# A change to a kernel

A Trainium2 kernel in Tile. Each change is traced through the code before it is run; then its result is given, and at the end why.

## The inputs

From the reference program:

~~~python
kernel_name = 'mk_adj_preln_d1_adj_768_0c56ca'
def setup_inputs(seed: int = 0):
    np.random.seed(seed)
    _w = jnp.asarray
    def _rec_inputs():
        import jax
        import jax.numpy as jnp
        _gk = jax.random.key(seed)
        x = -0.0001538 + 1 * jax.random.normal(jax.random.fold_in(_gk, 1), (128, 128, 768), jnp.float32)
        _a = jax.random.bernoulli(jax.random.fold_in(_gk, 2), 0.125, (128, 128, 128))
        _af = _a.astype(jnp.float32)
        _af = _af * jax.random.uniform(jax.random.fold_in(_gk, 3), (128, 128, 128), jnp.float32, 0.05, 0.999992)
        adj = _af
        return x, adj
    x, adj = _rec_inputs()
    def _L0_gnn_setup():
        import jax, jax.numpy as jnp
        import numpy as np
        B, N, D, H = (8, 1024, 768, 12)
        HD = D // H
        def _split_heads(x):
            b, n, _ = x.shape
            return x.reshape(b, n, H, HD).transpose(0, 2, 1, 3)
        key = jax.random.key(seed)
        ks = jax.random.split(key, 10)
        input_graph = jax.random.normal(ks[0], (B, N, D), dtype=jnp.float32)
        u = jax.random.uniform(ks[1], (B, N, N), dtype=jnp.float32)
        keep = jax.random.uniform(ks[2], (B, N, N)) < 0.15
        adj = jnp.where(keep, u, 0.0)
        s = 1.0 / np.sqrt(D)
        Wq = jax.random.normal(ks[3], (D, D), dtype=jnp.float32) * s
        bq = jnp.zeros((D,), dtype=jnp.float32)
        Wk = jax.random.normal(ks[4], (D, D), dtype=jnp.float32) * s
        bk = jnp.zeros((D,), dtype=jnp.float32)
        Wv = jax.random.normal(ks[5], (D, D), dtype=jnp.float32) * s
        bv = jnp.zeros((D,), dtype=jnp.float32)
        beta = jnp.asarray(0.1, dtype=jnp.float32)
        return {'input_graph': input_graph, 'adj': adj, 'Wq': Wq, 'bq': bq, 'Wk': Wk, 'bk': bk, 'Wv': Wv, 'bv': bv, 'beta': beta}
    _L0_gnn_all = _L0_gnn_setup()
    _L0_gnn_in = {k: v for k, v in _L0_gnn_all.items() if k in ('Wq', 'bq', 'Wk', 'bk', 'Wv', 'bv', 'beta', )}
    del _L0_gnn_all
    return {
        "x": x,
        "adj": adj,
        "L0_gnn_Wq": _L0_gnn_in["Wq"],
        "L0_gnn_bq": _L0_gnn_in["bq"],
        "L0_gnn_Wk": _L0_gnn_in["Wk"],
        "L0_gnn_bk": _L0_gnn_in["bk"],
        "L0_gnn_Wv": _L0_gnn_in["Wv"],
        "L0_gnn_bv": _L0_gnn_in["bv"],
        "L0_gnn_beta": _L0_gnn_in["beta"],
    }
~~~

## The kernel

This version passes the check below. Parts that the changes do not touch are left out, as marked.

~~~python
import math
from collections import deque
from contextlib import ExitStack
import concourse.bass as bass
import concourse.tile as tile
from concourse import mybir
from concourse.masks import make_identity
from concourse._compat import with_exitstack
F32 = mybir.dt.float32
I32 = mybir.dt.int32
U8 = mybir.dt.uint8
AF = mybir.ActivationFunctionType
ALU = mybir.AluOpType
AX = mybir.AxisListType
P = 128
HEADS = 12
GRP = 4
EPS = 1e-5
MASKED = -9000000000000000.0
SCORE_CAP = 60.0
BIAS_CAP = 20.0
SUM_CAP = 1e15
# ... lines 23 to 46 left out
PRODUCTS = (
# ... lines 48 to 57 left out
    ("S0", "T0", "a", (((0, 2), 1),)),
    ("A01", "T13", "b", (((0, 1), 1),)),
    ("A02", "T1", "c", (((0, 0), 1),)),
    ("S5", "B22", "a", (((1, 2), 1),)),
    ("S11", "T11", "b", (((1, 1), 1),)),
)
SUMS_A = (
    ("S9", "A01", "A10", 1), ("S10", "A11", "A12", 1), ("S2", "A10", "A00", -1), ("S8", "A10", "A11", 1),
    ("S6", "S2", "A02", 1), ("S3", "A00", "A01", 1), ("S7", "A01", "S10", -1), ("S14", "S7", "A02", 1),
    ("S0", "A00", "A02", -1), ("S5", "A12", "S6", -1), ("S11", "A11", "A01", -1),
)
SUMS_B = (
    ("T9", "-B01", "B12", -1), ("T2", "B01", "B02", 1), ("T2", "T2", "B22", 1), ("T10", "B10", "B12", 1),
    ("T0", "B00", "B02", 1), ("T12", "-B00", "B12", -1), ("T6", "T0", "B22", 1), ("T7", "T10", "B21", -1),
    ("T1", "T6", "B20", 1), ("T1", "T1", "B21", -1), ("T4", "T10", "B20", -1), ("T11", "B11", "B12", 1),
# ... lines 73 to 86 stand in the diff
    nc = tc.nc
    B, N, D = x.shape
    HD = D // HEADS
    NC = D // P
    NG = B // GRP
    W = GRP * N
    H2 = W // 2
    VH = D // 2
    VE = HD + 1
    ISCALE = math.sqrt(HD)
    SQ = 32
    NB = P // SQ
    QD = D // NB
    assert N == P and 2 * HD == P and B % GRP == 0 and W == 512 and NC == 6 and GRP == 4
    const = ctx.enter_context(tc.tile_pool(name="const", bufs=1))
    work = ctx.enter_context(tc.tile_pool(name="work", bufs=4))
    stat = ctx.enter_context(tc.tile_pool(name="stat", bufs=4))
    dram = ctx.enter_context(tc.tile_pool(name="dram", bufs=1, space=bass.MemoryType.DRAM))
    psum = ctx.enter_context(tc.tile_pool(name="psum", bufs=1, space=bass.MemoryType.PSUM))
    pairs = deque(psum.tile([P, 2, W], F32, name=f"pair{i}") for i in range(4))
    take, give = pairs.popleft, pairs.append
    xg, xp, A, full, biasT, vt, qk = {}, {}, {}, {}, {}, {}, {}
# ... lines 109 to 113 left out
        if (G, r) in ((0, 0), (1, 1)):
# ... lines 115 to 121 left out
    def load_x(G, r):
        home_x(G, r)
        src = x[G * GRP + 2 * r:G * GRP + 2 * r + 2].rearrange("g (b i) (a f) -> a i (g b) f", i=SQ, a=NB)
        for a in range(NB):
            nc.sync.dma_start(xp[G, r][a * SQ:(a + 1) * SQ], src[a])
    home_x(0, 0)
    for g in range(2):
        t = xg[0, g]
        for h, engine in enumerate((nc.sync, nc.scalar)):
            rows = slice(h * HD, (h + 1) * HD)
            engine.dma_start(t[rows].rearrange("p b f -> p (b f)"), x[g, rows])
    spot = 2 * RAW + 2 * D
    ident = flat(spot, spot + P)
    make_identity(nc, ident)
    mean8 = flat(spot + P, spot + 2 * P).rearrange("p (a i) -> p a i", i=SQ)
    nhalf = const.tile([P, 1], F32, name="nhalf")
# ... lines 138 to 143 stand in the diff
    nc.gpsimd.memset(seen, 0.0)
    vring = [const.tile([P, 2 * GRP, VE], F32, name=f"v{i}") for i in range(6)]
    nv = [0]
    wt = {}
    rows_of = {}
    for name, w in (("q", wq), ("k", wk), ("v", wv)):
        rows_of[name] = w.rearrange("(a c j) n -> a j c n", a=NB, j=SQ)
    def load_cols(engine, t, name, at, chunks=slice(0, NC)):
        for a in range(NB):
            engine.dma_start(t[a * SQ:(a + 1) * SQ], rows_of[name][a][:, chunks, at:at + t.shape[-1]])
    def raw_qk(u, t, parts, engines=(nc.sync, nc.sync)):
        v = t.rearrange("p (c i j n) -> p c i j n", c=NC, i=2, j=3)
        for lo, hi in parts:
            for i, name in enumerate(("q", "k")):
# ... lines 158 to 175 left out
    sequence = [(sl, n) for sl in ("qk0", "v", "qk1") for n in ORDER[sl]]
    resident = {key: const.tile([P, 7, P], F32, name=f"res_{key[0]}_{key[1]}") for key in (sequence[at] for at in RESIDENT)}
# ... lines 178 to 180 left out
    def prepare(sl):
        def home(name):
# ... lines 183 to 185 left out
            return work.tile([P, 7, P], F32, tag="T", name=f"prep_{sl}_{n}", bufs=RING)
# ... lines 187 to 195 left out
        def sums(name):
            for out, a, b, sign in SUMS_B:
                if out == name:
                    if out not in made:
                        made[out] = home(out)
                    at = [quarters(made[q]) if q in made else wt[sl, q] for q in (a.strip("-"), b)]
                    sum_to(nc.vector, quarters(made[out]), at[0], a[0] == "-", at[1], sign)
        def finish(name):
            n = [i for i, p in enumerate(PRODUCTS) if p[1] == name][0]
# ... lines 205 to 207 left out
            else:
                t, b = home(name), wt[sl, name]
                for z, c, i in ((0, 0, 0), (3, 1, 0), (4, 1, 1)):
                    nc.scalar.copy(t[:, z], b[:, c, i])
                rest(n, t, b[:, 0, 0], b[:, 0, 1], b[:, 1, 1])
        steps = []
        for group in (("T9",), ("T12",), ("T2",), ("T11",), ("B01",), ("B12",), ("B21",), ("B22",), ("T0", "T6", "T1"),
                      ("T10", "T7", "T4", "T13")):
            for name in group:
                if name[0] == "T":
                    steps.append(lambda name=name: sums(name))
# ... lines 219 to 225 stand in the diff
            G, sl, n = ring[nt[0]]
            nt[0] += 1
            t = tz[G, sl, n] = work.tile([P, 7, P], F32, tag="T", name=f"T_{G}_{sl}_{n}", bufs=RING)
            nc.sync.dma_start(t, kept[sl, n])
    raw_qk(0, flat(0, RAW), ((0, 1),), (nc.sync, nc.scalar))
    raw_qk(0, flat(0, RAW), ((1, 2),))
    load_x(0, 1)
    raw_qk(0, flat(0, RAW), ((2, 3),))
    tables = const.tile([P, 1], F32, name="tables")
    loaded = nc.scalar.activation(tables, nhalf, AF.Relu)
# ... lines 236 to 249 stand in the diff
        return st[G].rearrange("p b (h m) -> p b h m", h=2)[:, lo:hi, :, n]
    def moments_1(G, lo, hi):
        n = hi - lo
        bank = pm[G, lo, "bank"] = take()
        pm[G, lo] = bank[:, 0, 0:4 * n].rearrange("p (s b h) -> p s b h", s=2, h=2)
# ... lines 255 to 257 left out
        mean = stat.tile([P, n], F32, tag="mean", name=f"mean_{G}_{lo}", bufs=1)
        nc.vector.tensor_reduce(mean, pm[G, lo][:, 0], AX.X, ALU.add)
        d = stat.tile([P, n, 2], F32, tag="dev", name=f"dev_{G}_{lo}", bufs=1)
        nc.vector.tensor_tensor(d, halves(G, lo, hi, 1), mean[:, :, None].to_broadcast([P, n, 2]), ALU.add)
        nc.vector.tensor_tensor(d, d, d, ALU.mult)
        nc.vector.scalar_tensor_tensor(d, halves(G, lo, hi, 2), 2.0 / QD, d, op0=ALU.mult, op1=ALU.add)
        return mean, d
    def moments_2(G, lo, hi, mean, d):
# ... lines 266 to 269 left out
        ve = stat.tile([P, n], F32, tag="ve", name=f"ve_{G}_{lo}", bufs=1)
        nc.vector.tensor_reduce(ve, pm[G, lo][:, 1], AX.X, ALU.add)
        give(pm[G, lo, "bank"])
        nc.vector.tensor_scalar(ve, ve, -1.0, EPS, op0=ALU.mult, op1=ALU.add)
        r = stat.tile([P, n], F32, tag="rstd", name=f"rstd_{G}_{lo}", bufs=1)
        nc.gpsimd.tensor_tensor(r, ve, nhalf.to_broadcast([P, n]), ALU.pow)
        t = stat.tile([P, n], F32, tag="shift", name=f"shift_{G}_{lo}", bufs=1)
        shifted = nc.gpsimd.tensor_tensor(t, mean, r, ALU.mult)
        for b in range(lo, hi):
# ... lines 279 to 295 stand in the diff
        nc.vector.tensor_scalar(ve, mv[:, :, 1], EPS, None, op0=ALU.add)
        mean = stat.tile([P, GRP], F32, tag="meanrow", name=f"meanrow_{G}", bufs=1)
        nc.vector.tensor_scalar(mean, mv[:, :, 0], -1.0, None, op0=ALU.mult)
        t = stat.tile([P, 2, GRP], F32, tag="row2", name=f"row2_{G}", bufs=1)
        nc.gpsimd.tensor_tensor(t[:, 0], ve, nhalf.to_broadcast([P, GRP]), ALU.pow)
        nc.gpsimd.tensor_tensor(t[:, 1], mean, t[:, 0], ALU.mult)
        to = stat.tile([P, NB, 2, GRP], F32, tag="block2", name=f"block2_{G}", bufs=1)
        turned = dram.tile([SQ, NB, 2 * GRP], F32, name=f"turned_{G}")
        later(lambda: nc.sync.dma_start(turned.rearrange("i b s -> b i s"), t.rearrange("p s g -> p (s g)")), 5)
        later(lambda: nc.sync.dma_start(to.rearrange("p b s g -> p (b s g)"),
                                        turned.rearrange("i b s -> i (b s)")[None].to_broadcast([NB, SQ, NB * 2 * GRP])), 8)
        for g in range(GRP):
            for b in range(NB):
                rstd[G, g * NB + b], shift[G, g * NB + b] = to[:, b, 0, g:g + 1], to[:, b, 1, g:g + 1]
    def norm(G, g, lo=0, hi=NB):
# ... lines 311 to 319 left out
    def to_hT(G, r, k):
# ... lines 321 to 323 left out
    def sum_acts(G, name):
        _, a, b, sign = [row for row in SUMS_A if row[0] == name][0]
        t = full[G, name] = sbig[:, SPOT.index(name)]
        nc.vector.tensor_tensor(t, full[G, a], full[G, b], ALU.add if sign > 0 else ALU.subtract)
    def inner(G, name):
        t = full[G, name]
        e = nc.gpsimd
        e.tensor_tensor(t[:, 4:6], t[:, 1:2].to_broadcast([P, 2, P]), t[:, 0:4:3], ALU.subtract)
        e.tensor_tensor(t[:, 6], t[:, 0], t[:, 5], ALU.subtract)
        e.tensor_tensor(t[:, 7], t[:, 2], t[:, 6], ALU.subtract)
    def load_adj(G):
        t = work.tile([P, GRP, NB, SQ], F32, tag="adj", name=f"adj_{G}", bufs=1)
        src = adj[G * GRP:(G + 1) * GRP].rearrange("g (b i) (a j) -> a i (g b) j", i=SQ, a=NB)
        for a in range(NB):
            nc.sync.dma_start(t[a * SQ:(a + 1) * SQ].rearrange("p g b j -> p (g b) j"), src[a])
# ... lines 339 to 357 stand in the diff
        while len(deferred) < slots:
            deferred.append([])
        deferred[slots - 1].append(f)
    def overdue():
        if deferred:
            for f in deferred.popleft():
                f()
# ... lines 365 to 373 stand in the diff
            return t[:, i, g * N:(g + 1) * N]
        return t[:, 3 + 2 * g + i, :]
# ... lines 376 to 382 stand in the diff
        p = banks[chain].rearrange("p i (z w) -> p (i z) w", w=P)
        a = full[G, an]
        streamed = (sl, n) not in resident
        b = tz.pop((G, sl, n)) if streamed else resident[sl, n]
        acts = [a[:, z] for z in (0, 6, 4, 2, 7, 3, 5)]
        for z in range(7):
            lhs, rhs = (acts[z], b[:, z]) if sl == "v" else (b[:, z], acts[z])
            for q in range(0, P, HD):
                nc.tensor.matmul(p[q:q + HD, z, :], lhs[:, q:q + HD], rhs, start=(first and z % 4 == 0),
                                 stop=True, skip_group_check=True)
            turn()
        if streamed:
            load_T()
        yield
        for (r, j), sign in uses:
            key = (G, sl, r, j)
            op = ALU.add if sign > 0 else ALU.subtract
            if key not in qk:
                left[key] = sum(k == (r, j) for q in PRODUCTS for k, _ in q[3])
                t = qk[key] = home_qk(*key, zones=True)
                if sl == "v":
                    bias = bv_b[:, j * 2 * P:(j + 1) * 2 * P].rearrange("p (i n) -> p i n", i=2)
                    added[G] = nc.vector.tensor_tensor(t[:, 0:7:6], bias, p[:, 0:7:6], op)
                    nc.scalar.activation(t[:, 1:6], p[:, 1:6], AF.Copy, scale=float(sign))
                else:
                    oc = j + 3 * int(sl[2])
                    nc.scalar.activation(t[:, 0], p[:, 0], AF.Identity, bias=bqk[:, 0, oc:oc + 1], scale=float(sign))
                    nc.scalar.activation(t[:, 1:6], p[:, 1:6], AF.Copy, scale=float(sign))
                    opened[0] = nc.scalar.activation(t[:, 6], p[:, 6], AF.Identity, bias=bqk[:, 2, oc:oc + 1],
                                                     scale=float(sign))
            else:
                t = qk[key]
                added[G] = nc.vector.tensor_tensor(t, t, p[:, 0:7], op)
            left[key] -= 1
            if not left[key]:
                later(lambda r=r, j=j: decode(G, sl, r, j))
        if n == mine[-1]:
            give(banks.pop(chain))
        yield
    def decode(G, sl, r, j, e=nc.gpsimd):
        t = qk[G, sl, r, j]
        def twice(z):
            return t[:, z:z + 1].to_broadcast([P, 2, P])
        if sl != "v":
            e.tensor_tensor(t[:, 1:4:2], t[:, 1:4:2], twice(0), ALU.add)
            e.tensor_tensor(t[:, 2:5:2], t[:, 2:5:2], twice(1), ALU.add)
            e.tensor_tensor(t[:, 4], t[:, 4], t[:, 6], ALU.add)
            e.tensor_tensor(t[:, 5:7], t[:, 5:7], twice(2), ALU.add)
# ... lines 431 to 434 left out
            return t[:, z].rearrange("p (h d) -> p h d", d=HD)
        e.tensor_tensor(v[:, 0:2, 0:HD], heads(0), heads(3), ALU.add)
        e.tensor_tensor(t[:, 1], t[:, 1], t[:, 0], ALU.add)
        e.tensor_tensor(t[:, 2:5:2], t[:, 2:5:2], twice(1), ALU.add)
        e.tensor_tensor(v[:, 2:4, 0:HD], heads(4), heads(6), ALU.add)
# ... lines 440 to 467 stand in the diff
        if G not in sums:
            sums[G] = stat.tile([P, 6, 2, 2, 4], F32, tag="sm", name=f"sm_{G}", bufs=1)
            weighed[G] = 0
        t = sums[G][:, oc]
        nc.vector.tensor_scalar(t[:, 0, 0:n], pa[:, :, :, HD], TINY, None, op0=ALU.max)
        nc.vector.reciprocal(t[:, 1, 0:n], t[:, 0, 0:n])
        weighed[G] += 1
        if weighed[G] == 6:
            last = G == NG - 1
            if last:
                nc.vector.tensor_reduce(seen[:, 2 * NG:2 * NG + 1], sums[G][:, 3:6, :, 0], AX.XYZ, ALU.max)
            nc.vector.tensor_reduce(seen[:, G:G + 1], sums[G][:, 0:3 if last else 6].rearrange(
                "p o i r b -> p (o i r b)"), AX.X, ALU.max)
# ... lines 481 to 515 stand in the diff
        g0 = G * GRP + 2 * r
        t = xo[G, oc, r] = work.tile([P, 2, P], F32, tag="xo", name=f"xo_{G}_{oc}_{r}", bufs=3)
        nc.sync.dma_start(t, x[g0:g0 + 2, :, oc * P:(oc + 1) * P].rearrange("g n d -> n g d"))
        ps = take()
        for g in range(2):
            keys, queries = (side(G, u, r, j, i, g) for i in (1, 0))
            for i in range(2):
                h = slice(i * HD, (i + 1) * HD)
                for k in range(0, N, HD):
                    nc.tensor.matmul(ps[k:k + HD, i, g * N:(g + 1) * N], keys[h, k:k + HD], queries[h],
                                     start=True, stop=True)
        e = es[G, oc, r] = work.tile([P, 2, 2, N], F32, tag="e", name=f"e_{G}_{oc}_{r}", bufs=3)
        bias = biasT[G][:, 2 * r:2 * r + 2, :].rearrange("p g n -> p (g n)")[:, None].to_broadcast([P, 2, H2])
        e2 = e.rearrange("p i g n -> p i (g n)")
        nc.vector.scalar_tensor_tensor(e2, ps[:, :, 0:H2], SCORE_CAP * ISCALE, bias, op0=ALU.min, op1=ALU.add)
# ... lines 531 to 537 stand in the diff
            for g in range(2):
                h = 2 * oc + i
                for q in range(0, P, HD):
                    nc.tensor.matmul(pa[q:q + HD, 2 * g + i, :], es[G, oc, r][:, i, g, q:q + HD],
                                     vt[G, "v", r, h // 4][:, 4 * g + h % 4, :], start=True, stop=True)
        t = xo[G, oc, r]
        g0 = G * GRP + 2 * r
        def send():
            nc.sync.dma_start(out[g0:g0 + 2, :, oc * P:(oc + 1) * P].rearrange("g n d -> n g d"), t)
        if not late:
            weigh(G, oc, pa[:, None], o[:, None])()
            give(bank)
            nc.vector.tensor_add(t, t, o.rearrange("p (b j) d -> p b (j d)", j=2))
            send()
            return
        at = NS + 8 * (oc - 3)
        m = stat.tile([P, 2, 4], F32, tag="smhalf", name=f"sm_{G}_{oc}_{r}", bufs=3)
        nc.vector.tensor_scalar(m[:, 0], pa[:, :, HD], TINY, None, op0=ALU.max)
        nc.vector.reciprocal(m[:, 1], m[:, 0])
        for b in range(2):
            nc.scalar.activation(o[:, b], pa[:, b, 0:HD], AF.Copy, scale=m[:, 1, b:b + 1])
        nc.vector.tensor_scalar(over[:, at:at + 4], pa[:, :, HD], SUM_CAP, None, op0=ALU.is_ge)
        nc.vector.tensor_scalar(over[:, at + 4:at + 8], pa[:, :, HD], 1.0 / SUM_CAP, None, op0=ALU.is_le)
        for b in range(2, 4):
            to = t[:, b // 2, (b % 2) * HD:(b % 2 + 1) * HD]
            nc.vector.scalar_tensor_tensor(to, pa[:, b, 0:HD], m[:, 1, b:b + 1], to, op0=ALU.mult, op1=ALU.add)
# ... lines 564 to 582 stand in the diff
        for r in rows:
            for j in range(3):
                row0 = last if (r, j) == (1, 0) and sl == "qk0" else row0
                bank = take()
                p = bank[:, :, 0:H2]
                parts = (slice(0, N), slice(N, H2)) if sl == "qk0" and r == j == 0 else (slice(0, H2),)
                for at, k in [(at, k) for at in parts for k in range(3)]:
                    a, b = A[G, f"A{r}{k}"], wt[sl, f"B{k}{j}"]
                    for i in range(2):
                        for c in range(2):
                            lhs, rhs = b[:, c, i], a[:, c, at]
                            if sl == "v":
                                lhs, rhs = a[:, c, i * N:(i + 1) * N], b[:, c].rearrange("p i n -> p (i n)")
                            for q in range(0, P, HD) if sl == "qk1" else (slice(0, P),):
# ... lines 597 to 608 left out
                    if k == 2:
                        if sl == "v":
                            t = vt[G, sl, r, j] = vring[nv[0] % len(vring)]
                            nv[0] += 1
                            bias = bv_b[:, j * 2 * P:(j + 1) * 2 * P].rearrange("p (h d) -> p h d", d=HD)
                            added[G] = nc.vector.tensor_tensor(
                                t.rearrange("p (g h) e -> p g h e", g=2)[:, :, :, 0:HD],
                                bias[:, None, :, :].to_broadcast([P, 2, 4, HD]),
                                p.rearrange("p g (h d) -> p g h d", d=HD), ALU.add)
                        else:
                            t = qk[G, sl, r, j] = home_qk(G, sl, r, j)
                            oc = j + 3 * int(sl[2])
# ... lines 621 to 631 stand in the diff
    raw_v()
    nc.sync.dma_start(bv_b, bv[None, :].to_broadcast([P, D]))
    turned[0, "raw"] = load_adj(0)
    first = {}
    def rows_1(g, h):
        t = xg[0, g].rearrange("p b f -> p (b f)")
        if not h:
            first["st", g] = stat.tile([P, 2, nc.vector.BN_STATS_DIM], F32, tag="strow_0", name=f"strow0_{g}", bufs=2)
        s = first["st", g]
        with ExitStack() as behind:
            if g:
                behind.enter_context(tc.issue_after(first[("ve", "dve")[h]].ins))
            nc.vector.bn_stats(s[:, h, :], t[:, h * VH:(h + 1) * VH])
        if not h:
            return None
        mv = stat.tile([P, nc.vector.BN_AGGR_DIM], F32, tag="mvrow_0", name=f"mvrow0_{g}", bufs=2)
# ... lines 648 to 653 left out
    def rows_2(g, mv, r):
        v = xg[0, g].rearrange("p b (c j) -> p c b j", c=NC)
        for k in range(3):
            if not k:
                first["rows", g] = work.tile([P, 3, 2, P], F32, tag="e", name=f"rows_{g}", bufs=3)
# ... lines 659 to 669 left out
            give(bank)
    warm = take()
    for n in range(WARM):
        nc.tensor.matmul(warm[:, 0, 0:P], ident, ident, start=True, stop=True)
    give(warm)
# ... lines 675 to 677 left out
    got = rows_1(1, 1)
    def second():
        rows_2(1, *got)
        bank = take()
        nc.tensor.transpose(bank[:, 0, 0:2 * NC], bqk_rows, ident[0:2 * NC, 0:2 * NC])
# ... lines 683 to 690 stand in the diff
        for v in vring:
            nc.gpsimd.memset(v[:, :, HD:VE], 1.0)
    def half(step):
        if step == 0:
            for g in range(2, GRP):
                stats(0, g)
        elif step == 1:
            first["got"] = moments_1(0, 2 * NB, 4 * NB)
        else:
            first["pool"] = moments_2(0, 2 * NB, 4 * NB, *first["got"])
            for g in range(2, GRP):
                norm(0, g)
            for k in range(3):
                first["dve"] = to_hT(0, 1, k)
# ... lines 705 to 713 left out
    def add_raw(G):
        turned[G, "raw"] = load_adj(G)
    todo, steps, mom = {}, {}, []
    def then(at, f, *args):
        todo.setdefault(at, []).append(lambda: f(*args))
    def bias(G, *at):
        def go():
            if G not in steps:
                steps[G] = bias_steps(G)
            next(steps[G], None)
# ... lines 724 to 743 stand in the diff
            if prep:
                prep.popleft()()
    then(0, behind_rows, half, 0)
    then(3, half, 1)
    then(4, half, 2)
    for r in range(2):
        then(5, load_x, 1, r)
    for n in range(5, 18):
        then(n, after, step, 2)
    plain_slice(0, "qk0", todo)
    ordered = ctx.enter_context(ExitStack())
    ordered.enter_context(tc.manual_schedule())
    todo.clear()
    for g in range(GRP):
        then(g, stats, 1, g)
        then(12 + g, norm, 1, g)
    then(5, lambda: raw_qk(1, flat(0, RAW), ((0, 3),)))
    then(5, lambda: prep.extend(prepare("qk1")))
    then(8, lambda: mom.extend(moments_1(1, 0, GRP * NB)))
    then(10, lambda: moments_2(1, 0, GRP * NB, *mom))
    for n in range(18):
        then(n, step, 2 - (n < 4))
    bias(0, 9, 11, 14, 16)
# ... lines 767 to 841 stand in the diff
        then((at, "post"), f, G, *args)
    slice_z(G, "qk1", todo)
    while deferred:
        overdue()
    scores_half(G, 3, 0)
    scores_half(G, 4, 1)
    attend_half(G, 4, 0, False)
    nc.vector.tensor_scalar(over[:, 0:NS], seen, SUM_CAP, None, op0=ALU.is_ge)
    attend_half(G, 3, 0, True)
    attend_half(G, 4, 1, True)
    pf = take()
    nc.tensor.matmul(pf[0:1, 0, 0:NS + 24], ones, over, start=True, stop=True)
    nc.vector.tensor_reduce(bad, pf[0:1, 0, 0:NS + 24], AX.X, ALU.max)
    ordered.close()
@with_exitstack
def general(ctx, tc, x, adj, wq, bq, wk, bk, wv, bv, beta, out):
    nc = tc.nc
    B, N, D = x.shape
    HD = D // HEADS
    NC = D // P
    VH = D // 2
    SCALE = 1.0 / math.sqrt(HD)
    const = ctx.enter_context(tc.tile_pool(name="gconst", bufs=1))
    work = ctx.enter_context(tc.tile_pool(name="gwork", bufs=2))
    psum = ctx.enter_context(tc.tile_pool(name="gpsum", bufs=1, space=bass.MemoryType.PSUM))
# ... lines 867 to 870 left out
    beta_c = const.tile([P, 1], F32, name="g_beta")
    nc.sync.dma_start(beta_c, beta[None, :].to_broadcast([P, 1]))
    with tc.For_i(0, D, P) as at:
# ... lines 874 to 884 left out
        with tc.For_i(0, B, 1) as b:
# ... lines 886 to 892 left out
            bias = work.tile([P, N], F32, tag="bias", name="g_bias")
            nc.vector.tensor_scalar(bias, a, beta_c, None, op0=ALU.mult)
            kp = work.tile([P, N], U8, tag="kp", name="g_kp")
            nc.vector.tensor_scalar(kp, a, 0.0, None, op0=ALU.is_gt)
            st = work.tile([P, 2, nc.vector.BN_STATS_DIM], F32, tag="st", name="g_st")
            for s in range(2):
                nc.vector.bn_stats(st[:, s, :], xg[:, s * VH:(s + 1) * VH])
            mv = work.tile([P, nc.vector.BN_AGGR_DIM], F32, tag="mv", name="g_mv")
# ... lines 901 to 926 left out
            for j in range(2):
# ... lines 928 to 944 left out
                pa = psum.tile([P, HD], F32, tag="pa", name=f"g_pa{j}")
# ... lines 946 to 950 left out
def kernel(**inputs):
# ... lines 952 to 958 left out
    for name in _INS:
# ... lines 960 to 962 left out
        args.append(nc.dram_tensor(f"in_{name}_dram", a.shape, _mybir.dt.from_np(a.dtype), kind="ExternalInput").ap())
    for i, (shape, dtype) in enumerate(_OUTS):
        dt = _mybir.dt.from_np(_np.dtype(dtype))
        args.append(nc.dram_tensor(f"out_{i}_dram", shape, dt, kind="ExternalOutput").ap())
# ... lines 967 to 971 left out
~~~

## The check

Each version is built for the chip and then run in the instruction-level simulator with its race detector on. The run must end, and the outputs must be finite and agree with the reference within bounds. A version can fail by a data race, a semaphore race, a deadlock, NaN or inf, wrong values, a read of memory that it has not written, or a refusal by the build. The simulator fills memory that was never written with NaN and refuses most reads of bytes that still belong to an earlier tile. Tile gives a tile its slot at its first write; tiles of one tag take their slots in the order in which the code first writes them, while other ready work may be reordered; a deadlock over slots is found when the kernel is built.

## Change 1, to the kernel above

~~~diff
--- before.py
+++ after.py
@@ -73,14 +73,13 @@
     ("T11", "T11", "B21", -1), ("T13", "B11", "B01", -1), ("T13", "T13", "T10", -1),
 )
 SC_AT = 1
-AV_AT = (3, 6, 10)
-AV_Z = (4, 8, 11)
 WARM = 13
-ZORDER = (0, 4, 2, 8, 1, 6, 5, 3, 10, 7, 13, 9, 11, 12, 14)
-QORDER = (1, 4, 0, 8, 5, 2, 10, 3, 6, 7, 13, 9, 11, 12, 14)
+ZORDER = (1, 0, 3, 5, 2, 7, 10, 6, 11, 13, 4, 9, 14, 8, 12)
+QORDER = (4, 0, 1, 8, 2, 3, 5, 6, 7, 10, 9, 11, 13, 12, 14)
+LORDER = (1, 4, 0, 8, 5, 2, 10, 3, 6, 7, 13, 9, 11, 12, 14)
 ORDER = {"qk0": ZORDER, "v": ZORDER, "qk1": QORDER}
 RING = 5
-RESIDENT = (3, 8, 12, 17, 21, 26, 30, 35, 39, 44)
+RESIDENT = (3, 7, 10, 14, 18, 22, 25, 29, 33, 37, 40, 44)
 SPOT = ("S0", "S7", "S5", "S14", "S11", "S2", "S3", "S6", "S10", "S9", "S8")
 @with_exitstack
 def direct(ctx, tc, x, adj, wq, bq, wk, bk, wv, bv, beta, out, bad):
@@ -138,6 +137,9 @@
     nc.gpsimd.memset(nhalf, -0.5)
     ones = const.tile([P, 1], F32, name="ones")
     nc.gpsimd.memset(ones, 1.0)
+    masked = const.tile([P, 1], F32, name="masked")
+    nc.gpsimd.memset(masked, MASKED)
+    beta_s = const.tile([P, 1], F32, name="beta_s")
     NS = 2 * NG + 1
     seen = const.tile([P, NS], F32, name="seen")
     over = const.tile([P, NS + 24], F32, name="over")
@@ -219,7 +221,10 @@
             for name in group[1:] + group[:1]:
                 steps.append(lambda name=name: finish(name))
         return steps
-    ring = [(G, sl, n) for G in range(1, NG) for sl, n in sequence if (sl, n) not in resident]
+    def order_of(G, sl):
+        return LORDER if G == NG - 1 and sl == "qk1" else ORDER[sl]
+    ring = [(G, sl, n) for G in range(1, NG) for sl in ("qk0", "v", "qk1") for n in order_of(G, sl)
+            if (sl, n) not in resident]
     nt = [0]
     def load_T():
         if nt[0] < len(ring):
@@ -236,14 +241,14 @@
     beta_c = const.tile([P, 1], F32, name="beta_c")
     nc.scalar.dma_start(beta_c, beta[None, :].to_broadcast([P, 1]))
     bqk = const.tile([P, 3, NC], F32, name="bqk")
-    bqk_rows = work.tile([2 * NC, P], F32, tag="o", name="bqk_rows", bufs=2)
+    bqk_rows = work.tile([2 * NC, P], F32, tag="xo", name="bqk_rows", bufs=3)
     nc.scalar.dma_start(bqk_rows[0:NC], bq.rearrange("(c p) -> c p", p=P))
     nc.scalar.dma_start(bqk_rows[NC:2 * NC], bk.rearrange("(c p) -> c p", p=P))
     bv_b = const.tile([P, D], F32, name="bv_b")
     st, pm, rstd, shift = {}, {}, {}, {}
     def stats(G, g):
         if G not in st:
-            st[G] = stat.tile([P, GRP * NB, nc.vector.BN_STATS_DIM], F32, tag="st", name=f"st_{G}", bufs=1)
+            st[G] = work.tile([P, GRP * NB, nc.vector.BN_STATS_DIM], F32, tag="xo", name=f"st_{G}", bufs=3)
         for b in range(NB):
             nc.vector.bn_stats(st[G][:, g * NB + b, :], xg[G, g][:, b, :])
     def halves(G, lo, hi, n):
@@ -279,17 +284,19 @@
             rstd[G, b], shift[G, b] = r[:, b - lo:b - lo + 1], t[:, b - lo:b - lo + 1]
         return shifted
     rows = {}
-    def load_halves(G, g):
-        for h in range(2):
-            t = rows[G, g, h] = work.tile([P, VH], F32, tag=("adj", "adjT")[h], name=f"half_{G}_{g}_{h}", bufs=1)
-            nc.sync.dma_start(t, x[G * GRP + g, :, h * VH:(h + 1) * VH])
-    def row_stats(G, g):
-        if g == 0:
+    def load_half(G, n):
+        g, h = n // 2, n % 2
+        tag, bufs = ("adj", 1) if G == 2 else ("xo", 3)
+        t = rows[G, g, h] = work.tile([P, VH], F32, tag=tag, name=f"half_{G}_{g}_{h}", bufs=bufs)
+        nc.sync.dma_start(t, x[G * GRP + g, :, h * VH:(h + 1) * VH])
+    def half_stats(G, n):
+        g, h = n // 2, n % 2
+        if n == 0:
             rows[G] = stat.tile([P, GRP, 2, nc.vector.BN_STATS_DIM], F32, tag="strow", name=f"strow_{G}", bufs=1)
             rows[G, "mv"] = stat.tile([P, GRP, nc.vector.BN_AGGR_DIM], F32, tag="mvrow", name=f"mvrow_{G}", bufs=1)
-        for h in range(2):
-            nc.vector.bn_stats(rows[G][:, g, h, :], rows[G, g, h])
-        nc.vector.bn_aggr(rows[G, "mv"][:, g, :], rows[G][:, g])
+        nc.vector.bn_stats(rows[G][:, g, h, :], rows.pop((G, g, h)))
+        if h:
+            nc.vector.bn_aggr(rows[G, "mv"][:, g, :], rows[G][:, g])
     def row_moments(G):
         mv = rows[G, "mv"]
         ve = stat.tile([P, GRP], F32, tag="verow", name=f"verow_{G}", bufs=1)
@@ -339,19 +346,17 @@
         return t
     turned = {}
     def bias_steps(G):
-        a = turned[G] = work.tile([P, GRP, N], F32, tag="adjT", name=f"adjT_{G}", bufs=1)
-        nc.vector.transpose(a, turned.pop((G, "raw")).rearrange("p g b j -> p g (b j)"))
+        raw = turned.pop((G, "raw")).rearrange("p g b j -> p g (b j)")
+        t = biasT[G] = work.tile([P, GRP, N], F32, tag="biasT", name=f"biasT_{G}", bufs=2)
+        nc.vector.transpose(t, raw)
+        nc.scalar.activation(raw, raw, AF.Square, scale=beta_s)
         yield
-        t = biasT[G] = work.tile([P, GRP, N], F32, tag="biasT", name=f"biasT_{G}", bufs=2)
-        nc.vector.memset(t, MASKED)
-        kp = work.tile([P, GRP, N], U8, tag="kp", name=f"kp_{G}", bufs=1)
-        nc.vector.tensor_scalar(kp, a, 0.0, None, op0=ALU.is_gt)
-        nc.vector.tensor_scalar(a, a, beta_c, BIAS_CAP * ISCALE, op0=ALU.mult, op1=ALU.min)
+        nc.vector.tensor_reduce(seen[:, NG + G:NG + G + 1], raw.rearrange("p g n -> p (g n)"), AX.X, ALU.max)
         yield
-        nc.vector.copy_predicated(t, kp, a)
-        nc.scalar.activation(a, a, AF.Square, scale=1.0005 * math.sqrt(SUM_CAP) / (BIAS_CAP * ISCALE))
+        nc.vector.tensor_scalar(raw, t, 0.0, 0.0, op0=ALU.is_gt, op1=ALU.is_equal)
+        nc.vector.tensor_scalar(t, t, beta_c, BIAS_CAP * ISCALE, op0=ALU.mult, op1=ALU.min)
         yield
-        nc.vector.tensor_reduce(seen[:, NG + G:NG + G + 1], a.rearrange("p g n -> p (g n)"), AX.X, ALU.max)
+        nc.vector.copy_predicated(t, raw.bitcast(I32), masked[:, :, None].to_broadcast([P, GRP, N]))
     banks, added, opened = {}, {}, {}
     between, deferred, weighing = deque(), deque(), deque()
     def later(f, slots=1):
@@ -365,9 +370,13 @@
     def turn():
         while between and next(between[0], None) is None:
             between.popleft()
+    homes = deque(const.tile([P, 7, P], F32, name=f"home{i}") for i in range(7))
+    home_of = {}
     def home_qk(G, sl, r, j, zones=False):
-        t = work.tile([P, 7, P], F32, tag="qk", name=f"{sl}_{G}_{r}_{j}", bufs=7)
+        t = home_of[G, sl, r, j] = homes.popleft()
         return t if zones else t[:, 0:4].rearrange("p (i g) n -> p i (g n)", i=2)
+    def leave(*key):
+        homes.append(home_of.pop(key))
     def side(G, u, r, j, i, g):
         t = qk[G, f"qk{u}", r, j]
         if t.shape[1] == 2:
@@ -376,7 +385,7 @@
     left = {}
     def product_z(G, sl, n):
         an, bn, chain, uses = PRODUCTS[n]
-        mine = [i for i in ORDER[sl] if PRODUCTS[i][2] == chain]
+        mine = [i for i in order_of(G, sl) if PRODUCTS[i][2] == chain]
         first = n == mine[0]
         if first:
             banks[chain] = take()
@@ -440,28 +449,31 @@
         e.tensor_tensor(v[:, 4:8, 0:HD].rearrange("p (z h) d -> p z h d", z=2),
                         t[:, 5:7].rearrange("p z (h d) -> p z h d", d=HD),
                         heads(2)[:, None].to_broadcast([P, 2, 2, HD]), ALU.add)
+        leave(G, sl, r, j)
     es, xo = {}, {}
     def load_xo(G, oc):
         t = xo[G, oc] = work.tile([P, GRP, P], F32, tag="xo", name=f"xo_{G}_{oc}", bufs=3)
         nc.sync.dma_start(t, x[G * GRP:(G + 1) * GRP, :, oc * P:(oc + 1) * P].rearrange("g n d -> n g d"))
-    def scores(G, u, order=(2, 0, 1)):
-        order = [3 * u + j for j in order]
-        ps = {oc: take() for oc in order}
-        for oc in order:
-            for g in range(GRP):
-                keys, queries = (side(G, u, g // 2, oc % 3, i, g % 2) for i in (1, 0))
-                for i in range(2):
-                    r = slice(i * HD, (i + 1) * HD)
-                    for k in range(0, N, HD):
-                        nc.tensor.matmul(ps[oc][k:k + HD, i, g * N:(g + 1) * N], keys[r, k:k + HD], queries[r],
-                                         start=True, stop=True)
-            e = work.tile([P, 2, W], F32, tag="e", name=f"e_{G}_{oc}", bufs=3)
+    masking = deque()
+    def scores(G, u, j):
+        oc = 3 * u + j
+        ps = take()
+        for g in range(GRP):
+            keys, queries = (side(G, u, g // 2, j, i, g % 2) for i in (1, 0))
             for i in range(2):
-                es[G, oc, i] = e[:, i].rearrange("p (g n) -> p g n", g=GRP)
+                r = slice(i * HD, (i + 1) * HD)
+                for k in range(0, N, HD):
+                    nc.tensor.matmul(ps[k:k + HD, i, g * N:(g + 1) * N], keys[r, k:k + HD], queries[r],
+                                     start=True, stop=True)
+        for r in range(2):
+            leave(G, f"qk{u}", r, j)
+        def mask():
+            e = es[G, oc] = work.tile([P, 2, W], F32, tag="e", name=f"e_{G}_{oc}", bufs=3)
             bias = biasT[G].rearrange("p g n -> p (g n)")[:, None].to_broadcast([P, 2, W])
-            nc.vector.scalar_tensor_tensor(e, ps[oc], SCORE_CAP * ISCALE, bias, op0=ALU.min, op1=ALU.add)
-            give(ps[oc])
+            nc.vector.scalar_tensor_tensor(e, ps, SCORE_CAP * ISCALE, bias, op0=ALU.min, op1=ALU.add)
+            give(ps)
             nc.scalar.activation(e, e, AF.Exp, scale=1.0 / ISCALE)
+        masking.append(mask)
     sums, weighed = {}, {}
     def weigh(G, oc, pa, o):
         n = pa.shape[1]
@@ -481,35 +493,40 @@
         def divide():
             for r in range(n):
                 for b in range(4):
-                    nc.scalar.activation(o[:, r, b], pa[:, r, b, 0:HD], AF.Copy, scale=t[:, 1, r, b:b + 1])
+                    nc.scalar.activation(o[:, r, b, 0:HD], pa[:, r, b, 0:HD], AF.Copy, scale=t[:, 1, r, b:b + 1])
         return divide
     def attend(G, oc):
         between.append(attend_steps(G, oc))
     def attend_steps(G, oc):
-        o = work.tile([P, 2, 4, HD], F32, tag="o", name=f"o_{G}_{oc}", bufs=2)
         pair = take()
+        e = es[G, oc]
         for r in range(2):
             pa = pair[:, r, 0:4 * VE].rearrange("p (b e) -> p b e", e=VE)
             for g in range(2):
                 for i in range(2):
                     h = 2 * oc + i
+                    k = e[:, i].rearrange("p (g n) -> p g n", g=GRP)[:, 2 * r + g]
                     for q in range(0, P, HD):
-                        nc.tensor.matmul(pa[q:q + HD, 2 * g + i, :], es[G, oc, i][:, 2 * r + g, q:q + HD],
+                        nc.tensor.matmul(pa[q:q + HD, 2 * g + i, :], k[:, q:q + HD],
                                          vt[G, "v", r, h // 4][:, 4 * g + h % 4, :], start=True, stop=True,
                                          skip_group_check=True)
-                    if r == g == i == 1:
-                        both = pair[:, :, 0:4 * VE].rearrange("p r (b e) -> p r b e", e=VE)
-                        weighing.append(lambda: (weigh(G, oc, both, o)(), give(pair)))
-                    if r + g + i < 3:
+                    if 0 < 4 * r + 2 * g + i < 7:
                         yield True
+        o = e.rearrange("p i w -> p (i w)")[:, 0:8 * VE].rearrange("p (r b e) -> p r b e", r=2, e=VE)
         t = xo[G, oc]
+        def leave_pair():
+            nc.scalar.copy(o.rearrange("p r b e -> p r (b e)"), pair[:, :, 0:4 * VE])
+            give(pair)
+            later(lambda: weigh(G, oc, o, o)(), 2)
+        weighing.append(leave_pair)
         def add():
-            nc.gpsimd.tensor_add(t, t, o.rearrange("p a (b j) d -> p (a b) (j d)", j=2))
+            nc.gpsimd.tensor_tensor(t, t.rearrange("p g (i d) -> p g i d", i=2),
+                                    o[:, :, :, 0:HD].rearrange("p r (g i) d -> p (r g) i d", i=2), ALU.add)
         def send():
             nc.sync.dma_start(out[G * GRP:(G + 1) * GRP, :, oc * P:(oc + 1) * P].rearrange("g n d -> n g d"), t)
         ends = G == NG - 1
-        later(add, 1 if ends else 2)
-        later(send, 2 if ends else 6)
+        later(add, 2 if ends else 3)
+        later(send, 3 if ends else 6)
         yield True
     def scores_half(G, oc, r):
         u, j = oc // 3, oc % 3
@@ -531,7 +548,11 @@
         give(ps)
         nc.scalar.activation(e2, e2, AF.Exp, scale=1.0 / ISCALE)
     def attend_half(G, oc, r, late):
-        o = work.tile([P, 4, HD], F32, tag="o", name=f"o_{G}_{oc}_{r}", bufs=2)
+        if "o" not in left:
+            left["o"] = work.tile([P, 2 * NB, QD], F32, tag="x", name="o_last", bufs=1).rearrange("p m f -> p (m f)")
+            left["at"] = 0
+        o = left["o"][:, left["at"]:left["at"] + 2 * P].rearrange("p (b d) -> p b d", d=HD)
+        left["at"] += 2 * P
         bank = take()
         pa = bank[:, 0, 0:4 * VE].rearrange("p (b e) -> p b e", e=VE)
         for i in range(2):
@@ -564,19 +585,24 @@
         give(bank)
         nc.vector.tensor_add(t[:, 0], t[:, 0], o[:, 0:2].rearrange("p j d -> p (j d)"))
         send()
+    def behind_product(at, todo):
+        pending = [masking.popleft() for _ in range(len(masking))]
+        for f in todo.get(at, ()):
+            f()
+        for f in pending:
+            f()
+        while weighing:
+            weighing.popleft()()
+        overdue()
     def run(products, todo):
         for at, steps in enumerate(products):
             next(steps)
-            for f in todo.get(at, ()):
-                f()
-            while weighing:
-                weighing.popleft()()
-            overdue()
+            behind_product(at, todo)
             next(steps)
             for f in todo.get((at, "post"), ()):
                 f()
     def slice_z(G, sl, todo):
-        run([product_z(G, sl, n) for n in ORDER[sl]], todo)
+        run([product_z(G, sl, n) for n in order_of(G, sl)], todo)
     def plain_slice(G, sl, todo, rows=(0, 1)):
         n = 0
         row0 = None
@@ -621,11 +647,7 @@
                             for i in range(2):
                                 nc.scalar.activation(t[:, i, :], p[:, i, :], AF.Identity, bias=bqk[:, i, oc:oc + 1])
                         give(bank)
-                    for f in todo.get(n, ()):
-                        f()
-                    while weighing:
-                        weighing.popleft()()
-                    overdue()
+                    behind_product(n, todo)
                     for f in todo.get((n, "post"), ()):
                         f()
                     n += 1
@@ -683,8 +705,9 @@
         nc.scalar.copy(bqk[:, 0:2].rearrange("p i c -> p (i c)"), bank[:, 0, 0:2 * NC])
         give(bank)
         nc.gpsimd.tensor_tensor(bqk[:, 2], bqk[:, 1], bqk[:, 0], ALU.subtract)
+        nc.gpsimd.tensor_scalar(beta_s, beta_c, 1.0005 * math.sqrt(SUM_CAP) / BIAS_CAP, None, op0=ALU.mult)
         nc.gpsimd.tensor_scalar(beta_c, beta_c, ISCALE, None, op0=ALU.mult)
-        fold = const.tile([P, SQ], F32, name="fold")
+        fold = work.tile([P, SQ], F32, tag="xo", name="fold", bufs=3)
         with tc.issue_after(first["dve"].ins):
             nc.vector.tensor_reduce(fold, ident.rearrange("p (a i) -> p i a", i=SQ), AX.X, ALU.add)
         nc.vector.tensor_scalar(mean8, fold[:, None, :].to_broadcast([P, NB, SQ]), -0.125, None, op0=ALU.mult)
@@ -724,20 +747,20 @@
         for n in at:
             then(n, go)
     def attention(G, u, at):
-        for i, j in enumerate((2, 0, 1)):
-            then(at[i] - 3, load_xo, G, 3 * u + j)
-            then((at[i], "post"), attend, G, 3 * u + j)
+        for n, j in at:
+            then(n - 3, load_xo, G, 3 * u + j)
+            then((n, "post"), attend, G, 3 * u + j)
     def at_slots(f, G, slots):
         for at, names in slots:
             for name in names:
                 then(at, f, G, *((int(name[1]), int(name[2])) if f is to_hT else (name,)))
-    def activations(G):
-        at_slots(to_hT, G, ((1, ("A10",)), (4, ("A12",))))
-        at_slots(inner, G, ((2, ("A10",)), (5, ("A12",))))
-        at_slots(sum_acts, G, ((3, ("S8",)), (5, ("S9",)), (6, ("S2",)), (7, ("S6",)), (8, ("S10",)), (9, ("S0",)),
-                               (10, ("S3",)), (12, ("S7",))))
-    def rest_of_activations(G):
-        at_slots(sum_acts, G, ((0, ("S5",)), (6, ("S14",)), (9, ("S11",))))
+    def turn_act(G, slots):
+        for at, name in slots:
+            then(at, to_hT, G, int(name[1]), int(name[2]))
+            then(at, inner, G, name)
+    def sums_at(G, slots):
+        for at, name in slots:
+            then(at, sum_acts, G, name)
     prep = deque(prepare("qk0") + prepare("v"))
     def step(count):
         for _ in range(count):
@@ -767,75 +790,85 @@
     then(12, add_raw, 1)
     plain_slice(0, "v", todo)
     todo.clear()
-    then((SC_AT, "post"), scores, 0, 0)
-    attention(0, 0, (11, 13, 15))
+    for n, j in ((1, 0), (2, 1), (3, 2)):
+        then((n, "post"), scores, 0, 0, j)
+    attention(0, 0, ((11, 2), (13, 0), (15, 1)))
     for n in range(14):
         then(n, step, 2)
     then(1, halve_bias)
-    at_slots(to_hT, 1, ((2, ("A01",)), (3, ("A02",)), (9, ("A10",)), (10, ("A11",)), (11, ("A12",)), (16, ("A00",))))
-    at_slots(inner, 1, ((3, ("A01",)), (4, ("A02",)), (9, ("A10",)), (10, ("A11",)), (11, ("A12",)), (16, ("A00",))))
-    at_slots(sum_acts, 1, ((12, ("S9",)), (13, ("S8",)), (14, ("S10",)), (17, ("S2",))))
+    turn_act(1, ((2, "A01"), (3, "A02"), (9, "A10"), (10, "A11"), (11, "A12"), (16, "A00")))
+    sums_at(1, ((12, "S9"), (13, "S8"), (14, "S10"), (17, "S2")))
     bias(1, 4, 5, 6, 7)
-    for g, at in ((0, 12), (1, 15)):
-        then(at, row_stats, 2, g)
-    for g, at in ((0, 8), (1, 12), (2, 15)):
-        then(at, load_halves, 2, g)
+    for n, at in enumerate((8, 10, 12, 14, 16)):
+        then((at, "post"), load_half, 2, n)
+    for n, at in enumerate((10, 12, 14, 16)):
+        then(at, half_stats, 2, n)
     for n in range(RING):
         then(10 + n, load_T)
     plain_slice(0, "qk1", todo, (1, 0))
     for G in range(1, NG):
         more = G + 1 < NG
         todo.clear()
-        if G > 1:
-            rest_of_activations(G)
+        then(1, scores, G - 1, 1, 2)
+        then(3, scores, G - 1, 1, 0)
+        then((5, "post"), scores, G - 1, 1, 1)
+        attention(G - 1, 1, ((7, 2), (10, 0), (12, 1)))
+        if G == 1:
+            sums_at(1, ((0, "S6"), (1, "S7"), (2, "S0"), (3, "S3"), (5, "S5"), (7, "S14"), (9, "S11")))
+            then((0, "post"), load_x, 2, 0)
+            for n, at in enumerate((0, 2, 4, 6)):
+                then(at, half_stats, 2, 4 + n)
+                if n:
+                    then((at - 2, "post"), load_half, 2, 4 + n)
+            then(7, row_moments, 2)
+            then((9, "post"), add_raw, 2)
         else:
-            at_slots(sum_acts, 1, ((0, ("S3", "S6")), (2, ("S0",)), (3, ("S7",)), (5, ("S5",)), (6, ("S14",)), (9, ("S11",))))
-        for n, j in ((0, 2), (2, 0), (3, 1)):
-            then((n, "post"), scores, G - 1, 1, (j,))
-        attention(G - 1, 1, AV_Z)
-        if G == 1:
-            then(0, load_x, 2, 0)
-            then(1, row_stats, 2, 2)
-            then(1, load_halves, 2, 3)
-            then(4, row_stats, 2, 3)
-            then(5, row_moments, 2)
-            then(6, add_raw, 2)
-        elif more:
-            bias(G + 1, 3, 5, 7, 12)
+            sums_at(G, ((0, "S0"), (2, "S3"), (3, "S5"), (4, "S8"), (8, "S14"), (9, "S11")))
+            if more:
+                for g in range(2):
+                    for h in range(2):
+                        then((2 * g + h, "post"), norm, G + 1, g, 2 * h, 2 * h + 2)
+                turn_act(G + 1, ((5, "A01"), (6, "A00"), (7, "A02")))
+                then((8, "post"), load_x, G + 1, 1)
+                then((9, "post"), add_raw, G + 1)
         slice_z(G, "qk0", todo)
         todo.clear()
-        for n, j in ((0, 2), (2, 0), (3, 1)):
-            then((n, "post"), scores, G, 0, (j,))
+        then(0, scores, G, 0, 2)
+        then(2, scores, G, 0, 1)
+        then(7, scores, G, 0, 0)
         if more:
+            bias(G + 1, 0, 2, 3, 5)
             for g in range(2):
                 for h in range(2):
-                    then((2 * g + h, "post"), norm, G + 1, g, 2 * h, 2 * h + 2)
-            for g in range(2, GRP):
-                then(10 + g, norm, G + 1, g)
-            at_slots(to_hT, G + 1, ((5, ("A01",)), (6, ("A00",)), (7, ("A02",)), (14, ("A11",))))
-            at_slots(inner, G + 1, ((6, ("A01",)), (7, ("A00",)), (8, ("A02",)), (14, ("A11",))))
-            then(7, load_x, G + 1, 1)
+                    then((2 * g + h, "post"), norm, G + 1, g + (G > 1) * 2, 2 * h, 2 * h + 2)
             if G == 1:
-                bias(2, 0, 1, 3, 4)
+                turn_act(2, ((5, "A01"), (6, "A00"), (7, "A02"), (14, "A11")))
+                then((8, "post"), load_x, 2, 1)
+                for g in range(2, GRP):
+                    then((10 + g, "post"), norm, 2, g)
+            else:
+                turn_act(G + 1, ((6, "A11"),))
             if G + 2 < NG:
-                for g, at in enumerate((8, 11, 14)):
-                    then(at, row_stats, G + 2, g)
-                for g, at in enumerate((5, 8, 11, 14)):
-                    then(at, load_halves, G + 2, g)
+                for n in range(3):
+                    then((3 + n, "post"), load_half, G + 2, n)
+                for n, at in enumerate((7, 8, 9, 11, 12, 13, 14)):
+                    then(at, half_stats, G + 2, n)
+                    if n + 3 < 2 * GRP:
+                        then((at, "post"), load_half, G + 2, n + 3)
         slice_z(G, "v", todo)
         todo.clear()
         if not more:
             break
-        attention(G, 0, AV_AT)
-        activations(G + 1)
+        attention(G, 0, ((3, 2), (7, 0), (10, 1)))
+        turn_act(G + 1, ((3, "A10"), (4, "A12")))
+        sums_at(G + 1, ((5, "S9"), (6, "S2"), (7, "S6"), (9, "S10"), (11, "S7")))
         if G + 2 < NG:
-            then(2, row_stats, G + 2, 3)
+            then(0, half_stats, G + 2, 7)
             then(4, row_moments, G + 2)
-            then(5, load_x, G + 2, 0)
-            then(7, add_raw, G + 2)
+            then((6, "post"), load_x, G + 2, 0)
         slice_z(G, "qk1", todo)
     for at, f, *args in (
-        (0, load_xo, 0), (0, load_xo, 1), (0, load_xo, 2), (1, attend, 2), (4, attend, 0), (7, attend, 1),
+        (0, load_xo, 0), (0, load_xo, 1), (0, load_xo, 2), (2, attend, 2), (5, attend, 0), (8, attend, 1),
         (9, scores_half, 3, 1), (10, scores_half, 5, 0), (11, attend_half, 3, 1, False), (12, attend_half, 5, 0, False),
         (12, scores_half, 5, 1), (13, scores_half, 4, 0), (14, attend_half, 5, 1, True),
     ):
~~~

### Trace

1. The diff, hunk by hunk.
 - Constants: new `ZORDER`, `QORDER`, `LORDER`; `RESIDENT` grows from 10 to 12.
 - New [P,1] tiles `masked` and `beta_s`.
 - `order_of` feeds `ring`, `product_z` and `slice_z`.
 - `bqk_rows`, `st` and `fold` move to tag "xo" (3 slots).
 - `load_half`/`half_stats` use tag "adj" for group 2, else "xo".
 - `bias_steps` drops `adjT` and `kp` and works in `raw` and `biasT`.
 - The "qk" tag becomes seven const `home` tiles with a deque.
 - `scores` takes one column and defers its mask through `masking`.
 - `attend_steps` copies the PSUM pair into the `e` tile, then defers `weigh` and `add`.
 - `attend_half` carves `o` from a tile of tag "x".
 - `behind_product` is new; the schedule tables change.

2. Space. Two more residents cost 2 x 7 x 128 x 4 = 7168 B per partition. Removed: `adjT` 2048, `kp` 512, "o" 2 x 2048 = 4096, `st` 16 x 6 x 4 = 384, `fold` 128, together 7168. The "xo" maximum stays at 2048 B because a half row is 1536 B. Net growth is the two [P,1] tiles, some tens of bytes. No total can be formed from the printed lines, and growth is small.

3. `bias_steps`. Is `raw` overwritten too early? Stage 1 transposes `raw` into `t`, then ScalarE squares `raw` in place; that is a write after a read of one tile, which Tile orders. Stage 2 reduces `raw` into `seen`. Stage 3 writes `raw` as (t > 0) == 0, so 1.0 marks the absent edges, then scales `t` by `beta_c` and caps it. Stage 4 copies `masked` where the I32 view is nonzero; the bits of 1.0 are nonzero. `beta_s` carries 1.0005*sqrt(SUM_CAP)/BIAS_CAP times the raw beta, because its line stands before `beta_c` is multiplied by ISCALE. The values agree with the old ones.

4. Tag "adj", one slot. For group 2, halves 0 to 4 load at posts 8, 10, 12, 14, 16, and stats for 0 to 3 run at 10, 12, 14, 16. Half 4 is read at slot 0 of the next slice, then half 5 loads at (0,"post"), half 6 at (2,"post"), half 7 at (4,"post"), read at 2, 4, 6. `add_raw(2)` comes at (9,"post"). Each load follows the last read of its predecessor, so no cycle forms.

5. Tag "xo", three slots, middle group. `attend` registered post slot A runs its matmuls in product A+1; its send is deferred 6 and issues at A+6. In qk0 the loads come at 4, 7, 9 and the sends at 13, 16, 18, which means v slots 1 and 3 for the last two. The halves of G+2 load at v posts 3, 4, 5, after those sends. Stats at 7, 8, 9, 11, 12 each free a slot before the matching load. In qk1 slot 0 `load_xo` runs with only half 7 live; later loads are at 4 and 7, with sends at 9, 13 and 16. Never more than three are live in program order.

6. `attend_half` storage. Six calls of 256 floats take 1536 floats, and [2*NB, QD] = 8 x 192 = 1536. It fits exactly. The earlier users of tag "x" are partly in lines left out.

7. `homes`. Group 0 takes six for qk0; in its qk1 slice the first new home is taken at n = 2, after `scores(0,0,0)` left two at (1,"post"), so the deque holds enough. For z slices the first use of each key depends on the `PRODUCTS` rows left out, and so do the PSUM pair counts. Neither is decided here.

8. Deferred order in `attend_steps`, ordinary group. Index 4r+2g+i runs 0 to 7 and yields after 1 to 6, so call 1 covers indices 0 and 1, call 6 ends at index 6, and call 7 does index 7, appends `leave_pair` to `weighing`, and calls `later(add, 3)` and `later(send, 6)`. `product_z` calls `turn()` seven times, so all of this occurs inside product A+1, before `behind_product`. There `weighing.popleft()()` runs `leave_pair`: copy, `give(pair)`, `later(weigh, 2)`. Then `overdue()` pops entry 0. So `weigh` sits in entry 1 and `add` in entry 2: weigh runs at A+2, add at A+3. Correct.

9. The same for the last group. `ends` is true for G = NG-1 = 31 (B = 128, GRP = 4). Is `add` still behind `weigh`? `later(add, 2 if ends else 3)` puts `add` in `deferred[1]` during call 7, inside product A+1. Then `behind_product` runs `leave_pair`, whose `later(lambda: weigh(G, oc, o, o)(), 2)` appends to `deferred[1]` also, after `add`. `later` does `deferred[slots - 1].append(f)`, and `overdue` runs `for f in deferred.popleft(): f()` in list order. With attend at 2, the matmuls are in product 3; the lists after slot 3 hold [..., add, weigh] at the front, and slot 4 runs add first, then weigh. Attend at 5 and 8 give slots 7 and 10 the same way.

10. What add then reads. `o` is the view of `e` filled by `nc.scalar.copy(...)` from the pair: unnormalised sums in columns 0 to 63 and the denominator in column HD. `add` computes t = x + unnormalised sum. `weigh` afterwards divides `o` in place, and nothing reads it again except as tile history. `send`, in entry 2, stores `t` at slot 5. Tile tracks dependencies in program order, so it keeps the early read before the divide: no race, no unwritten bytes, just the wrong operand.

11. Size of the error. About 12.5 percent of 128 neighbours give roughly 16 terms of exp(score), so the stored attention term for group 31, columns oc 0, 1, 2, is larger by its softmax denominator, on the order of tens. That covers half the columns of four graphs. The sums stay far from SUM_CAP, so `bad` is not raised by this.

12. Remaining places. In `attend_steps` the `weigh` input `pa` is now the SBUF view `o`, with column HD kept because `divide` writes only 0:HD. The GpSimd add touches SBUF only, which the Trainium skill's GPSIMD page requires, since that engine has no PSUM access. The mask deferred to the following slot reads `ps` before `give(ps)`.

13. Weighing. The fault of step 9 holds on every schedule, since the Python order fixes it. Build refusal from home or pair shortage cannot be shown from the printed lines. The forecast is finite output with wrong values in the last group.

Verdict before the run: it gives wrong values (chance of passing: 5 in 100).

### Result

The version deadlocked.

~~~text
DeadlockException: Deadlock detected!
Tile adj_1_716 (needed by I-717, InstDMACopy from kernel.py::345) is waiting for a slot of tag 'adj' of pool 'work' (bufs=1); all of that tag's slots are held by adj_0_168.
Tile prep_qk1_1_784 (needed by I-785, InstTensorScalarPtr from kernel.py::175) is waiting for a slot of tag 'T' of pool 'work' (bufs=5); all of that tag's slots are held by prep_qk1_0_772, prep_v_11_713, prep_v_3_698, prep_v_7_700, prep_v_8_711.
If the tiles on a line above must be live at the same time, raise bufs= for their tag or give some of them another tag.
  line 1000, in kernel: with _tile.TileContext(nc) as tc:
~~~

## Trying a fix

The first line says that `adj_1`, loaded by `then(12, add_raw, 1)`, lacks the one "adj" slot, held by `adj_0`. `bias(0, 9, 11, 14, 16)` once finished with `raw` at 9. The change makes stage 3 write it at 14 and stage 4 read it at 16. The second line stops `prep_qk1_1` on VectorE: all five "T" slots are full, four with `prep_v` tiles whose stores are likely queued behind the `adj_1` load. Stage 4 stands behind that VectorE work under `manual_schedule`, closing the cycle. A load that follows slot 16 breaks the cycle; moving it to 17 leaves the stages alone and precedes its first use at slot 4 of the next slice. Separately, step 9's fault holds: in the last group `weigh` must be queued ahead of `add`.

~~~diff
--- before.py
+++ after.py
@@ -518,5 +518,5 @@
             nc.scalar.copy(o.rearrange("p r b e -> p r (b e)"), pair[:, :, 0:4 * VE])
             give(pair)
-            later(lambda: weigh(G, oc, o, o)(), 2)
+            later(lambda: weigh(G, oc, o, o)(), 1 if G == NG - 1 else 2)
         weighing.append(leave_pair)
         def add():
@@ -788,5 +788,5 @@
         then(n, step, 2 - (n < 4))
     bias(0, 9, 11, 14, 16)
-    then(12, add_raw, 1)
+    then(17, add_raw, 1)
     plain_slice(0, "v", todo)
     todo.clear()
~~~

At slot 17 the load waits only for instructions earlier in program order, so this cycle cannot form. The other "adj" loads already follow their predecessors' last uses. In the last group `weigh` now runs in the slot of the copy, and `add` one slot later. No tile or byte is added. The risk lies in left-out lines: the new product order against the activation sums, and the users of tag "x". The build reached scheduling, so the deques never ran empty. Chance of passing: 80 in 100.

The patched version passed the check.

The run confirms that the two edits together pass; it was not run on a chip. Neither edit was tested alone, so the second is supported only by the recount of step 9. The patch cures both faults. It moves the `adj_1` load from slot 12 to slot 17, behind the last use of `raw` at 16, and drops the last group's one-slot wait between copy and `weigh`.

## Why change 1 failed

The rule follows from `bufs=1` and the kept order of `tc.manual_schedule()`: a slot's last user must not depend on anything queued behind the next owner's first write. That write waits for the last user and holds up what is queued behind it on its engine. A last use placed later in the code than that write is only a delay where nothing closes the cycle; placing it ahead rules the cycle out. Before the change the transpose into `adjT` at slot 9 was the raw tile's last use, and that protected the load at 12.

The second rule: calls deferred into one list run in the order of their `later` calls, so a producer must be registered first or given an earlier list. Three slots against two for `weigh` protect the other groups.

The build stopped while the instructions were being ordered, so no program existed and nothing could reach a chip.

The trace in hindsight. Step 4 went wrong. "Each load follows the last read of its predecessor, so no cycle forms" was claimed for tag "adj" after checking only the group 2 halves and `add_raw(2)`; the handover from group 0's raw tile to group 1's was never placed on the slots. Step 3 walked all four stages and saw `raw` used to the end, but asked only about data order, not how long the slot stays held. Setting `bias(0, 9, 11, 14, 16)` beside `then(12, add_raw, 1)` would have shown 16 after 12, which is the place to look for a cycle.

Step 13's forecast of finite output fell with it.

The second fault, in steps 9 and 10, recounts correctly, but no run showed it: the build stopped first, and the patched version already orders `weigh` ahead of `add` in the last group.

To carry over. When a change makes a step work in place in a bufs=1 tile instead of copying out of it, list the slot of that tile's new last use and compare it with the slot of the tag's next first write, for every group, the first handover included.
